# A change to a kernel

A Trainium2 kernel in raw Bass. Each change is traced through the code before it is run; then its result is given, and at the end why.

## The inputs

From the reference program:

~~~python
kernel_name = 'mk_macaron_d1_jaxref_r8_f149ac'
_drawn_inputs = setup_inputs
def setup_inputs(seed: int=0):
    np.random.seed(seed)
    _w = jnp.asarray
    def _L0_attn_setup():
        import jax, jax.numpy as jnp
        import numpy as np
        H = 512
        D = H // 4
        key = jax.random.key(seed)
        k1, k2, k3, k4, k5 = jax.random.split(key, 5)
        x = jax.random.normal(k1, (4, 512, H), dtype=jnp.float32)
        s_in = 1.0 / np.sqrt(H)
        Wqkv = jax.random.normal(k2, (H, 3 * D), dtype=jnp.float32) * s_in
        bqkv = jax.random.normal(k3, (3 * D,), dtype=jnp.float32) * 0.01
        Wo = jax.random.normal(k4, (D, H), dtype=jnp.float32) * (1.0 / np.sqrt(D))
        bo = jax.random.normal(k5, (H,), dtype=jnp.float32) * 0.01
        return {'x': x, 'Wqkv': Wqkv, 'bqkv': bqkv, 'Wo': Wo, 'bo': bo}
    _L0_attn_in = _L0_attn_setup()
    def _L0_ffn_setup():
        import jax, jax.numpy as jnp
        import numpy as np
        TOP_K = 2
        key = jax.random.key(seed)
        k0, k1, k2 = jax.random.split(key, 3)
        B, S, D, H, E = (4, 256, 512, 512, 8)
        sc = 1.0 / np.sqrt(D).astype(np.float32)
        x = jax.random.normal(k0, (B, S, D), dtype=jnp.float32)
        W_gate = jax.random.normal(k1, (D, E), dtype=jnp.float32) * sc
        b_gate = jnp.zeros((E,), dtype=jnp.float32)
        W_e = jax.random.normal(k2, (E, D, H), dtype=jnp.float32) * sc
        b_e = jnp.zeros((E, H), dtype=jnp.float32)
        return {'x': x, 'W_gate': W_gate, 'b_gate': b_gate, 'W_e': W_e, 'b_e': b_e}
    _L0_ffn_in = _L0_ffn_setup()
    _d = {'L0_attn_x': _L0_attn_in['x'], 'L0_attn_Wqkv': _L0_attn_in['Wqkv'], 'L0_attn_bqkv': _L0_attn_in['bqkv'], 'L0_attn_Wo': _L0_attn_in['Wo'], 'L0_attn_bo': _L0_attn_in['bo'], 'L0_ffn_W_gate': _L0_ffn_in['W_gate'], 'L0_ffn_b_gate': _L0_ffn_in['b_gate'], 'L0_ffn_W_e': _L0_ffn_in['W_e'], 'L0_ffn_b_e': _L0_ffn_in['b_e']}
    _x0 = _d['L0_attn_x']
    _d['L0_attn_x'] = jax.random.normal(jax.random.fold_in(jax.random.key(seed), 1), (4, 256, 512), dtype=_x0.dtype)
    del _x0
    return _d
def setup_inputs(seed=0):
    import zlib
    import numpy as np
    out = dict(_drawn_inputs(seed))
    spreads = {'L0_ffn_b_gate': (0.0, 0.1), 'L0_ffn_b_e': (0.0, 0.1)}
    factors = {'L0_attn_bqkv': 2.964, 'L0_attn_bo': 4.171}
    for name, (base, spread) in spreads.items():
        noise = np.random.default_rng([zlib.crc32(name.encode()), seed]).standard_normal(out[name].shape)
        drawn = base * np.exp(spread * noise) if base else spread * noise
        out[name] = jnp.asarray(drawn.astype(out[name].dtype))
    for name, factor in factors.items():
        out[name] = (out[name] * factor).astype(out[name].dtype)
    return out
~~~

## The kernel

This version passes the check below. Parts that the changes do not touch are left out, as marked.

~~~python
from contextlib import ExitStack
import concourse.bass as bass
from concourse import mybir
P = 128
ALU = mybir.AluOpType
ACT = mybir.ActivationFunctionType
F32 = mybir.dt.float32
F32R = mybir.dt.float32r
BF16 = mybir.dt.bfloat16
I32 = mybir.dt.int32
U32 = mybir.dt.uint32
AX_X = mybir.AxisListType.X
EPS = 1e-5
TOP_K = 2
def macaron_kernel(nc, x_in, w_qkv, b_qkv, w_o, b_o, w_gate, b_gate, w_e, b_e, out):
    B, S, H = x_in.shape
    E, _, HO = w_e.shape
    D = w_o.shape[0]
    T = B * S
    NT = T // P
    NC = H // P
    TB = S // P
    J = NT * TOP_K
    JB = TB * TOP_K
    NS = T * TOP_K // P + E - 1
    WE = NC * H
    SCALE = float(D) ** -0.5
    HALF_MEAN = 0.5 / TOP_K
    NO_PAIR = 2 * TOP_K * T
    assert S == 2 * P and D == P and HO == H and H == 512 and NT <= 8 and NT % 2 == 0
    assert T & (T - 1) == 0
    x_rows = x_in.rearrange("b s h -> (b s) h")
    out_rows = out.rearrange("b s h -> (b s) h")
    with ExitStack() as ctx:
        def sb(name, shape, dt=F32, at=ctx):
            return at.enter_context(nc.sbuf_tensor(name, shape, dt))
        def psum(name, shape):
            return ctx.enter_context(nc.psum_tensor(name, shape, F32))
        def sem(name):
            return ctx.enter_context(nc.semaphore(name))
# ... lines 41 to 50 stand in the diff
        with ExitStack() as loading:
# ... lines 52 to 62 stand in the diff
        mv = sb("mv", [P, MR, 2])
        var_eps = sb("var_eps", [P, MR])
        rstd = sb("rstd", [P, MR])
        neg_half = sb("neg_half", [P, TB])
        logit_t = sb("logit_t", [E, S])
        top = sb("top", [P, TB, 8])
        topi = sb("topi", [P, TB, 8], U32)
        topf = sb("topf", [P, TB, TOP_K])
        onehot = sb("onehot", [P, NT, TOP_K, E], BF16)
# ... lines 72 to 78 stand in the diff
        thresh = sb("thresh", [P, E, NT])
        part_id = sb("part_id", [P, 1])
        place_id = sb("place_id", [P, J])
        zeros_e = sb("zeros_e", [P, E])
        ntile = sb("ntile", [P, E])
        incl = sb("incl", [P, E])
        excl = sb("excl", [P, E])
        rank_f = sb("rank_f", [P, J])
        rank_u = sb("rank_u", [P, J], U32)
        slot_r = sb("slot_r", [P, J], U32)
        rank_t = sb("rank_t", [P, J], U32)
        start_t = sb("start_t", [P, J])
        slot_t = sb("slot_t", [P, J])
        place_lo = sb("place_lo", [P, NS])
        place = sb("place", [P, NS], U32)
# ... lines 94 to 99 stand in the diff
        pinv = sb("pinv", [P, TB])
        with ExitStack() as shared:
# ... lines 102 to 122 stand in the diff
            xt_lo = sb("xt_lo", [P, 2, H], F32R, at=shared)
# ... lines 124 to 131 stand in the diff
        v_ps = psum("v_ps", [P, 512])
        sp_ps = psum("sp_ps", [P, 512])
        g_ps = psum("g_ps", [P, 512])
        rk_ps = psum("rk_ps", [P, 512])
        y_ps = [y0_ps, qk_ps]
        be_ps = [y0_ps, qk_ps, v_ps, sp_ps]
        gate_ps = g_ps[0:E, 0:S]
# ... lines 139 to 145 stand in the diff
        be_in = sem("be_loaded")
        raw_in = [sem(f"raw_loaded{n}") for n in range(2 * E)]
        att_in = sem("attention_weights_loaded")
        const_made = sem("const_made")
        const_step = sem("const_step")
        be_done = sem("be_done")
        be_copied = sem("be_copied")
        be_copied_act = sem("be_copied_act")
        hi_made = sem("hi_made")
        lo_made_dve = sem("lo_made_dve")
# ... lines 156 to 160 left out
        xn_stored = [sem(f"xn_stored{s}") for s in range(NT)]
        tp_full = sem("tp_full")
# ... lines 163 to 166 left out
        logit_read = sem("logit_read")
        onehot_made = sem("onehot_made")
        rank_done = sem("rank_done")
        rank_read = sem("rank_read")
        in_tile_made = sem("in_tile_made")
        mark_made = sem("mark_made")
        row_made = sem("row_made")
        row_hot_made = sem("row_hot_made")
# ... lines 175 to 187 stand in the diff
        bo_added = sem("bo_added")
        qk_done = sem("qk_done")
        qk_copied = sem("qk_copied")
        v_done = sem("v_done")
        v_made = sem("v_made")
        score_done = sem("score_done")
        nmax_made = sem("nmax_made")
        prob_made = sem("prob_made")
        pt_done = sem("pt_done")
        pt_copied = sem("pt_copied")
        ot_done = sem("ot_done")
        ot_copied = sem("ot_copied")
        wo_done = sem("wo_done")
        x_att = sem("x_att")
# ... lines 202 to 216 stand in the diff
        def xn_at(n):
            s = xn_slot(n)
            return xn[:, s, :] if s < XN else xn_more[:, s - XN, :]
        def last_in_slot(n):
# ... lines 221 to 232 stand in the diff
            return w[:, n * (WE // 2):(n + 1) * (WE // 2)]
        def split_lo(eng, n, done):
# ... lines 235 to 241 stand in the diff
            return sum(1 for t in range(NS) if t % ring == s)
        block = ctx.enter_context(nc.Block())
        @block.sync
        def _(sp):
            for b in range(B):
                sp.dma_start(x[:, TB * b:TB * (b + 1), :],
                             x_rows[b * S:(b + 1) * S, :].rearrange("(t p) h -> p t h", p=P)
                             ).then_inc(x_in_sem[b], 16)
            for n in range(2 * E):
                if n >= AHEAD:
                    sp.wait_ge(hi_made, n - AHEAD + 1)
                rows = w_e[n // 2].rearrange("(c p) h -> p c h", p=P)
                sp.dma_start(half(raw, n).rearrange("p (c h) -> p c h", h=H),
                             rows[:, NC // 2 * (n % 2):NC // 2 * (n % 2 + 1), :]
                             ).then_inc(raw_in[n], 16)
            sp.wait_ge(gathered[XG - 1], 16)
            sp.dma_start(wqkv[:], w_qkv.rearrange("(c p) n -> p c n", p=P)).then_inc(att_in, 16)
            sp.dma_start(wo[:], w_o).then_inc(att_in, 16)
            sp.dma_start(bqk[:], b_qkv[0:2 * D].rearrange("(j d) -> d j", j=2),
# ... lines 261 to 291 stand in the diff
            steps = [0]
            def link(ins):
                steps[0] += 1
                ins.then_inc(const_step, 1)
                pool.wait_ge(const_step, steps[0])
            pool.memset(ones_row[:], 1.0).then_inc(const_made, 1)
            link(pool.memset(ident[:], 0.0))
            pool.affine_select(out=ident[:], in_=ident[:], compare_op=ALU.not_equal, fill=1.0, base=0,
                               pattern=[[-1, P]], channel_multiplier=1).then_inc(const_made, 1)
            pool.memset(neg_half[:], -0.5).then_inc(const_made, 1)
            pool.iota(iota_e[:], pattern=[[1, E]], base=0, channel_multiplier=0,
                      allow_small_or_imprecise_dtypes=True).then_inc(const_made, 1)
            link(pool.memset(ones[:], 1.0))
            pool.affine_select(out=before[:], in_=ones[:], compare_op=ALU.is_gt, fill=0.0, base=0,
                               pattern=[[1, P]], channel_multiplier=-1).then_inc(const_made, 1)
            pool.iota(iota_r[:], pattern=[[1, P]], base=0, channel_multiplier=0,
                      allow_small_or_imprecise_dtypes=True).then_inc(const_made, 1)
            pool.iota(iota_t[:], pattern=[[1, NS]], base=0, channel_multiplier=0,
                      allow_small_or_imprecise_dtypes=True).then_inc(const_made, 1)
            pool.iota(thresh[:], pattern=[[0, E], [P, NT]], base=0, channel_multiplier=0,
                      allow_small_or_imprecise_dtypes=True).then_inc(const_made, 1)
            pool.iota(part_id[:], pattern=[[0, 1]], base=0, channel_multiplier=1,
                      allow_small_or_imprecise_dtypes=True).then_inc(const_made, 1)
            pool.iota(place_id[:].rearrange("p (t k) -> p t k", k=TOP_K), pattern=[[P, NT], [T, TOP_K]],
# ... lines 316 to 321 stand in the diff
                pool.wait_ge(var_made, n // TB + 1)
                if n >= MR:
                    pool.wait_ge(xn_made, n - MR + TB)
                pool.tensor_tensor(rstd[:, s:s + TB], var_eps[:, s:s + TB], neg_half[:], ALU.pow
                                   ).then_inc(rstd_made, 1)
            def gather(f, t):
                if t >= XG:
                    pool.wait_ge(tp_full, use_no[(f"exp{f}", t - XG)] + 1)
                pool.indirect_dma_start(
                    out=xg[:, t % XG, :], out_offset=None, in_=xn_dram[f][:, :],
                    in_offset=bass.IndirectOffsetOnAxis(ap=tok[:, t:t + 1], axis=0)
                ).then_inc(gathered[t % XG], 16)
            def scatter(f, t):
                pool.wait_ge(yrow_made, f * NS + t + 1)
                pool.indirect_dma_start(
                    out=z_dram[f][:, :], out_offset=bass.IndirectOffsetOnAxis(ap=place[:, t:t + 1], axis=0),
                    in_=yrow[:, t % YB, :], in_offset=None, bounds_check=TOP_K * T - 1, oob_is_err=False
                ).then_inc(scattered[t % YB], 16)
            def experts(f):
                pool.wait_ge(tok_made, f + 1)
                for s in range(NT):
                    pool.wait_ge(xn_stored[s], 16 * stores_from(s, len(norms) if f else NT))
                for t in range(XG):
                    gather(f, t)
                for t in range(NS):
# ... lines 347 to 355 stand in the diff
                    pool.wait_ge(xn_made, norm_no[("att", i)] + 1)
# ... lines 357 to 363 stand in the diff
            for n in POOL_HALVES:
                split_lo(pool, n, lo_made_pool)
            experts(0)
            pool.wait_ge(att_in, 16 * ATT_LOADS)
            deviations("att", 0)
            attention_input(1)
            add_bo(0)
            add_bo(1)
# ... lines 372 to 378 stand in the diff
                    deviations("att", b + 2)
# ... lines 380 to 385 stand in the diff
            act.dma_start(wg[:], w_gate.rearrange("(c p) e -> p c e", p=P)).then_inc(gate_in, 16)
            act.dma_start(bg[:], b_gate.rearrange("(e a) -> e a", a=1),
                          allow_slow_non_contiguous=True).then_inc(gate_in, 16)
            def split_hi(n):
                act.wait_ge(raw_in[n], 16)
                act.activation(half(whi, n), half(raw, n), ACT.Copy).then_inc(hi_made, 1)
            def store_xn(f, i):
# ... lines 393 to 396 left out
            def copy_gate(f, b):
                for i in range(TB * b, TB * (b + 1)):
                    n = use_no[(f"g{f}", i)]
# ... lines 400 to 402 left out
                    act.wait_ge(tp_full, n + 1)
# ... lines 404 to 412 left out
            def copy_att(b):
                for i in range(TB * b, TB * (b + 1)):
                    n = use_no[("att", i)]
                    if b:
                        act.wait_ge(v_done, b)
                    act.wait_ge(tp_full, n + 1)
# ... lines 419 to 421 left out
            def mark_partition(f):
                act.wait_ge(in_tile_made, f + 1)
                act.activation(mark[:, 0, :, :], in_tile[:], ACT.Identity, scale=part_id[:]
                               ).then_inc(mark_made, 1)
            def experts(f):
                n0 = use_no[(f"exp{f}", 0)]
                def hi_rows(t, full, done):
                    act.wait_ge(tp_full, full)
                    if done is not None:
                        act.wait_ge(exp_done, done)
                    act.activation(xt_hi[:, t % 2, :], tp_ps[(n0 + t) % 2][:], ACT.Copy
                                   ).then_inc(tp_copied, 1)
                def relu(t, made, sent):
                    act.wait_ge(ypre_made, made)
                    if sent is not None:
                        act.wait_ge(scattered[t % YB], sent)
                    act.activation(yrow[:, t % YB, :], ypre[:, t % 2, :], ACT.Relu,
                                   scale=HALF_MEAN).then_inc(yrow_made, 1)
                def sent(t):
                    return 16 * (f * slot_uses(YB, t % YB) + t // YB)
                def tile(t):
                    if t + 1 < NS:
                        hi_rows(t + 1, n0 + t + 2, f * NS + t or None)
                    relu(t, f * NS + t + 1, sent(t) or None)
                hi_rows(0, n0 + 1, None)
                for t in range(HEAD + STEP):
                    tile(t)
                with act.Fori(1, LOOPS) as r:
                    for j in range(STEP):
                        t = HEAD + j
                        hi_rows(t + 1, r * STEP + (n0 + t + 2), r * STEP + (f * NS + t))
                        relu(t, r * STEP + (f * NS + t + 1), r * (16 * STEP // YB) + sent(t))
# ... lines 454 to 466 left out
                    act.wait_ge(x_att, TB * b)
                for q in range(TB):
                    act.activation(prob[:, q, :], sp_ps[:, q * S:(q + 1) * S], ACT.Exp,
                                   bias=nmax[:, q:q + 1], scale=SCALE,
                                   accum_out=psumrow[:, q:q + 1]).then_inc(prob_made, 1)
            act.wait_ge(gate_in, 32)
            for b in range(B):
# ... lines 474 to 483 stand in the diff
                split_hi(n)
            for e in BE_ACT:
                act.wait_ge(be_done, e + 1)
                act.activation(be_bc[:, e * H:(e + 1) * H], be_ps[e % len(be_ps)][:], ACT.Copy
                               ).then_inc(be_copied_act, 1)
            experts(0)
            act.wait_ge(att_in, 16 * ATT_LOADS)
            copy_att(0)
            copy_qk(0)
# ... lines 493 to 498 stand in the diff
                if b + 1 < B:
                    copy_qk(b + 1)
                act.wait_ge(pt_done, b + 1)
                if b:
                    act.wait_ge(ot_done, b)
                act.activation(pt[:].rearrange("p t s -> p (t s)"), sp_ps[:], ACT.Copy
                               ).then_inc(pt_copied, 1)
# ... lines 506 to 515 left out
        def _(pe):
            def warm_up(n, bank=rk_ps):
                for _ in range(n):
                    pe.matmul(bank[:], ones[:], ones[:].unsqueeze(1).broadcast_to([P, 4, P]),
                              start=True, stop=True)
            def broadcast_be(e):
                if e >= len(be_ps):
                    pe.wait_ge(be_copied, e - len(be_ps) + 1)
                pe.matmul(be_ps[e % len(be_ps)][:], ones_row[:], be_bc[0:1, e * H:(e + 1) * H],
                          start=True, stop=True).then_inc(be_done, 1)
            def transpose_xn(kind, b):
                for i in range(TB * b, TB * (b + 1)):
                    n, m = use_no[(kind, i)], norm_no[(kind, i)]
                    pe.wait_ge(xn_made, m + 1)
                    if n >= 2:
                        if n - 2 in exp_uses:
                            pe.wait_ge(xt_made, exp_uses[n - 2] + 1)
                        else:
                            pe.wait_ge(tp_copied, n - 1)
                    for c in range(NC):
# ... lines 536 to 542 stand in the diff
                    pe.wait_ge(logit_read, f * B + b)
                for c in range(NC):
                    last = pe.matmul(gate_ps, wg[:, c, :], xt_gate[:, c, :],
                                     start=(c == 0), stop=(c == NC - 1))
                last.then_inc(gate_done, 1)
            def transpose_logits(f, b):
                pe.wait_ge(gate_copied, f * B + b + 1)
                for i in range(TB):
                    last = pe.transpose(logit_ps[:, i, :], logit_t[:, i * P:(i + 1) * P], ident[0:E, 0:E])
                last.then_inc(logit_done, 1)
            def count(f, b):
# ... lines 554 to 556 left out
                elif f:
                    pe.wait_ge(rank_read, B + 1)
                for i in range(TB * b, TB * (b + 1)):
                    for k in range(TOP_K):
                        pe.matmul(rank[:, i, :], before[:], onehot[:, i, k, :],
                                  start=(i == 0 and k == 0), stop=False, skip_group_check=True)
                        rest = onehot[:, i, k, :].unsqueeze(1).broadcast_to([P, NT - i, E])
                        last = pe.matmul(rank[:, i + 1:NT + 1, :], ones[:], rest,
                                         start=False, stop=(i == NT - 1 and k == TOP_K - 1),
                                         skip_group_check=True)
                last.then_inc(rank_done, 1)
            def token_list(f):
                pe.wait_ge(mark_made, 2 * (f + 1))
                for j in range(J):
                    if j % JB == 0:
                        pe.wait_ge(row_hot_made, (f * J + j) // JB + 1)
                    last = pe.matmul(list_ps, row_hot[:, j, :], mark[:, :, j, :],
                                     start=(j == 0), stop=(j == J - 1))
                last.then_inc(list_done, 1)
                warm_up(WARM[f])
            def experts(f):
                n0 = use_no[(f"exp{f}", 0)]
                def transposes(t, landed, free_sem, free):
                    pe.wait_ge(gathered[t % XG], landed)
                    pe.wait_ge(free_sem, free)
                    for c in range(NC):
                        last = pe.transpose(tp_ps[(n0 + t) % 2][:, c * P:(c + 1) * P],
                                            xg[:, t % XG, c * P:(c + 1) * P], ident[:])
                    last.then_inc(tp_full, 1)
                def product(t, tile_no, copied, made, read):
                    e = pe.value_load(eid[0:1, bass.ds(tile_no, 1)], min_val=0, max_val=E - 1)
# ... lines 588 to 591 left out
                    for rows, w in ((xt_hi, whi), (xt_hi, wlo), (xt_lo, whi)):
                        if rows is xt_lo:
                            pe.wait_ge(xt_made, made)
                        for c in range(NC):
                            last = pe.matmul(y_ps[t % 2][:], rows[:, t % 2, c * P:(c + 1) * P],
                                             w[:, bass.ds(e * WE + c * H, H)],
                                             start=(n == 0), stop=(n == 3 * NC - 1))
                            n += 1
                    last.then_inc(exp_done, 1)
                def landed(t):
                    return 16 * (f * slot_uses(XG, t % XG) + t // XG + 1)
# ... lines 603 to 611 left out
                if f == 0:
                    warm_up(WARM_SPLIT)
                    pe.wait_ge(lo_made_dve, len(DVE_HALVES))
# ... lines 615 to 617 left out
                for t in range(HEAD):
                    tile(t)
                with pe.Fori(0, LOOPS) as r:
                    for j in range(STEP):
                        t = HEAD + j
                        transposes(t + 1, r * (16 * STEP // XG) + landed(t + 1), xt_made,
                                   r * STEP + (f * NS + t))
                        product(t, r * STEP + t, r * STEP + (n0 + t + 1), r * STEP + (f * NS + t + 1),
                                r * STEP + (f * NS + t - 1))
                for t in range(REST, NS):
                    tile(t)
            def project_qk(b):
                pe.wait_ge(tp_copied, use_no[("att", TB * (b + 1) - 1)] + 1)
# ... lines 631 to 679 left out
            pe.wait_ge(const_made, CONSTS)
# ... lines 681 to 683 left out
            for _ in range(2):
                broadcast_be(biases.pop(0))
            for b in range(B):
                transpose_xn("g0", b)
                if b:
                    transpose_logits(0, b - 1)
                broadcast_be(biases.pop(0))
# ... lines 691 to 695 left out
            broadcast_be(biases.pop(0))
            transpose_logits(0, B - 1)
            count(0, B - 1)
            broadcast_be(biases.pop(0))
# ... lines 700 to 704 left out
            transpose_xn("att", 0)
# ... lines 706 to 708 left out
            for b in range(B):
                if b + 1 < B:
                    transpose_xn("att", b + 1)
# ... lines 712 to 722 left out
                if b:
                    transpose_xn("g1", b - 1)
# ... lines 725 to 730 left out
            transpose_xn("g1", B - 1)
# ... lines 732 to 738 left out
        def _(dve):
# ... lines 740 to 744 left out
            def link(ins):
                dve.wait_ge(dve_step, step(ins))
            def copy_be(e):
                dve.wait_ge(be_done, e + 1)
                dve.tensor_copy(be_bc[:, e * H:(e + 1) * H], be_ps[e % len(be_ps)][:]).then_inc(be_copied, 1)
            def moments(kind, b):
                n = norm_no[(kind, TB * b)]
                s = n % MR
                read = []
                for i in range(TB):
                    if (kind, b) == ("att", 0):
                        add_z(0, i)
                        dve.wait_ge(x_ffn, i + 1)
# ... lines 758 to 764 left out
                dve.tensor_scalar(var_eps[:, s:s + TB], mv[:, s:s + TB, 1], EPS, None,
                                  ALU.add).then_inc(var_made, 1)
            def normalise(kind, b):
                for i in range(TB * b, TB * (b + 1)):
                    n = norm_no[(kind, i)]
                    s = n % MR
                    if last_in_slot(n) is not None:
                        dve.wait_ge(tp_full, use_no[norms[last_in_slot(n)]] + 1)
# ... lines 773 to 775 left out
                    dve.tensor_scalar(xn_at(n), x[:, i, :], mv[:, s, 0:1], rstd[:, s:s + 1],
                                      ALU.subtract, ALU.mult).then_inc(xn_made, 1)
            def choose(f, b):
# ... lines 779 to 788 left out
                link(dve.tensor_copy(topf[:], topi[:, :, 0:TOP_K]))
                dve.tensor_tensor(onehot[:, TB * b:TB * (b + 1), :, :],
                                  iota_e[:].unsqueeze(1).unsqueeze(1).broadcast_to([P, TB, TOP_K, E]),
                                  topf[:].unsqueeze(3).broadcast_to([P, TB, TOP_K, E]),
# ... lines 793 to 795 left out
            def pick_rank(f, b):
                tiles = slice(TB * b, TB * (b + 1))
                dve.wait_ge(rank_done, f * B + b + 1)
                dve.tensor_tensor(picked[:, tiles], onehot[:, tiles],
                                  rank[:, tiles, :].unsqueeze(2).broadcast_to([P, TB, TOP_K, E]),
                                  ALU.mult).then_inc(rank_read, 1)
            def sum_rank(b):
                tiles = slice(TB * b, TB * (b + 1))
                return dve.tensor_reduce(rank_f[:, pair_columns(b)],
                                         picked[:, tiles].rearrange("p t k e -> p (t k) e"), AX_X, ALU.add)
# ... lines 806 to 813 left out
            def split_rank(f, b):
                pick_rank(f, b)
                dve.wait_ge(rank_read, f * (B + 1) + b + 1)
                link(sum_rank(b))
                link(rank_to_int(b))
                rank_row(b).then_inc(row_made, 1)
                step(rank_tile(b))
            def row_hots(f, b):
                dve.wait_ge(row_made, f * B + b + 1)
                dve.tensor_tensor(row_hot[:, pair_columns(b), :],
                                  iota_r[:].unsqueeze(1).broadcast_to([P, JB, P]),
                                  slot_r[:, pair_columns(b)].unsqueeze(2).broadcast_to([P, JB, P]),
                                  ALU.is_equal).then_inc(row_hot_made, 1)
            def tile_experts(f):
                link(dve.tensor_tensor(passed[:], iota_t[0:1, :].unsqueeze(2).broadcast_to([1, NS, E]),
# ... lines 829 to 834 stand in the diff
                                  thresh[:], ALU.is_gt).then_inc(rank_read, 1)
                dve.wait_ge(rank_read, (f + 1) * (B + 1))
                rank_step = step(sum_rank(B - 1))
                tile_step = step(dve.tensor_reduce(ntile[:], above[:], AX_X, ALU.add))
                dve.wait_ge(dve_step, rank_step)
                rank_step = step(rank_to_int(B - 1))
                dve.wait_ge(dve_step, tile_step)
                tile_step = step(dve.tensor_tensor_scan(incl[:], ntile[:], zeros_e[:], 0.0, ALU.add, ALU.add))
# ... lines 843 to 845 left out
                tile_step = step(dve.tensor_tensor(excl[:], incl[:], ntile[:], ALU.subtract))
                rank_step = step(rank_tile(B - 1))
                dve.wait_ge(dve_step, tile_step)
                link(dve.tensor_tensor(picked[:], onehot[:], excl[:].unsqueeze(1).unsqueeze(1)
                                       .broadcast_to([P, NT, TOP_K, E]), ALU.mult))
                link(dve.tensor_reduce(start_t[:], picked[:].rearrange("p t k e -> p (t k) e"), AX_X, ALU.add))
                link(dve.tensor_tensor(slot_t[:], start_t[:], rank_t[:], ALU.add))
                dve.tensor_tensor(in_tile[:], iota_t[:].unsqueeze(1).broadcast_to([P, J, NS]),
                                  slot_t[:].unsqueeze(2).broadcast_to([P, J, NS]), ALU.is_equal
                                  ).then_inc(in_tile_made, 1)
                dve.wait_ge(in_tile_made, f + 1)
                dve.tensor_tensor(mark[:, 1, :, :], in_tile[:],
                                  place_id[:].unsqueeze(2).broadcast_to([P, J, NS]),
                                  ALU.mult).then_inc(mark_made, 1)
# ... lines 860 to 863 left out
                link(dve.tensor_scalar(place_lo[:], list_ps[:, 0, :], float(NO_PAIR), None, ALU.add))
                link(dve.tensor_tensor(place[:], list_ps[:, 1, :], place_lo[:], ALU.add))
                dve.tensor_single_scalar(tok[:], place[:], T - 1, ALU.bitwise_and).then_inc(tok_made, 1)
                if f:
                    tile_experts(f)
                for n in halves_left:
                    split_lo(dve, n, lo_made_dve)
            def experts(f):
                n0 = use_no[(f"exp{f}", 0)]
# ... lines 873 to 876 left out
                def bias(t, tile_no, done, used):
                    e = dve.value_load(eid[0:1, bass.ds(tile_no, 1)], min_val=0, max_val=E - 1)
                    dve.wait_ge(exp_done, done)
                    if used is not None:
                        dve.wait_ge(yrow_made, used)
                    dve.tensor_tensor(ypre[:, t % 2, :], y_ps[t % 2][:],
                                      be_bc[:, bass.ds(e * H, H)], ALU.add).then_inc(ypre_made, 1)
# ... lines 884 to 889 left out
                for t in range(HEAD):
                    tile(t)
                with dve.Fori(0, LOOPS) as r:
                    for j in range(STEP):
                        t = HEAD + j
                        lo_rows(t + 1, r * STEP + (n0 + t + 2))
                        bias(t, r * STEP + t, r * STEP + (f * NS + t + 1), r * STEP + (f * NS + t - 1))
                for t in range(REST, NS):
                    tile(t)
            def add_z(f, i):
# ... lines 900 to 917 stand in the diff
                    add_z(0, i)
                dve.wait_ge(x_ffn, TB * (b + 1))
            def add_bv(b):
                dve.wait_ge(v_done, b + 1)
                if b >= 2:
                    dve.wait_ge(ot_done, b - 1)
                dve.tensor_tensor(v_ring[b % 2][:], v_ps[:, 0:TB * D].rearrange("p (t d) -> p t d", t=TB),
                                  bv_bc[:].unsqueeze(1).broadcast_to([P, TB, D]), ALU.add
                                  ).then_inc(v_made, 1)
            biases = [e for e in range(E) if e not in BE_ACT]
            for b in range(B):
                dve.wait_ge(x_in_sem[b], 16)
                moments("g0", b)
                if b:
                    normalise("g0", b - 1)
            normalise("g0", B - 1)
            for _ in range(2):
# ... lines 935 to 940 stand in the diff
                    split_rank(0, b - 1)
                choose(0, b)
                if b + 1 < B:
                    split_lo(dve, todo.pop(0), lo_made_dve)
                if b:
                    row_hots(0, b - 1)
            route(0, todo)
            experts(0)
            moments("att", 0)
            normalise("att", 0)
            add_z_batch(1)
# ... lines 952 to 957 stand in the diff
                if b:
                    dve.wait_ge(prob_made, TB * b)
                link(dve.tensor_reduce(smax[:], sp_ps[:].rearrange("p (q k) -> p q k", q=TB), AX_X, ALU.max))
                dve.tensor_scalar(nmax[:], smax[:], -SCALE, None, ALU.mult).then_inc(nmax_made, 1)
                if b:
                    dve.wait_ge(x_att, TB * b)
                    moments("g1", b - 1)
                if b + 2 < B:
                    add_z_batch(b + 2)
                if b:
                    normalise("g1", b - 1)
                if b + 2 < B:
                    moments("att", b + 2)
                if b + 1 < B:
                    add_bv(b + 1)
                if b + 2 < B:
                    normalise("att", b + 2)
# ... lines 975 to 980 left out
                link(dve.reciprocal(pinv[:], psumrow[:]))
                for q in range(TB):
# ... lines 983 to 985 left out
                    dve.scalar_tensor_tensor(out=x[:, i, :], in0=y_ps[q][:], scalar=pinv[:, q:q + 1],
                                             in1=x[:, i, :], op0=ALU.mult, op1=ALU.add).then_inc(x_att, 1)
            dve.wait_ge(x_att, TB * B)
            moments("g1", B - 1)
            normalise("g1", B - 1)
# ... lines 991 to 998 left out
            for i in range(NT):
# ... lines 1000 to 1002 left out
def kernel(**inputs):
# ... lines 1004 to 1009 left out
    for name in _INS:
        a = _np.ascontiguousarray(inputs[name])
        arrays[f"in_{name}_dram"] = a
        args.append(nc.dram_tensor(f"in_{name}_dram", a.shape, _mybir.dt.from_np(a.dtype),
                                   kind="ExternalInput").ap())
    out = nc.dram_tensor("out_0_dram", inputs['L0_attn_x'].shape, _mybir.dt.float32,
                         kind="ExternalOutput").ap()
# ... lines 1017 to 1019 left out
~~~

## The check

Each version is built for the chip and then run in the instruction-level simulator with its race detector on. The run must end, and the outputs must be finite and agree with the reference within bounds. A version can fail by a data race, a semaphore race, a deadlock, NaN or inf, wrong values, a read of memory that it has not written, or a refusal by the build. The simulator fills memory that was never written with NaN and refuses most reads of bytes that still belong to an earlier tile.

## Change 1, to the kernel above

~~~diff
--- before.py
+++ after.py
@@ -41,10 +41,9 @@
         xn_dram = [nc.dram_tensor(f"xn_dram{f}", [T, H], F32, kind="Internal") for f in range(2)]
         z_dram = [nc.dram_tensor(f"z_dram{f}", [TOP_K * T, H], F32, kind="Internal") for f in range(2)]
         XN = 4
-        XG = 4
-        YB = 4
+        XG = 3
+        YB = 3
         ZB = 2
-        ZT = 6
         MR = 8
         x = sb("x", [P, NT, H])
         whi = sb("whi", [P, E * WE], F32R)
@@ -52,11 +51,13 @@
             raw = sb("raw", [P, E * WE], at=loading)
         wlo = sb("wlo", [P, E * WE], F32R)
         be_bc = sb("be_bc", [P, E * H])
+        with ExitStack() as end:
+            z_mid = sb("z_mid", [P, 2, TOP_K, H], at=end)
         wqkv = sb("wqkv", [P, NC, 3 * D])
         wo = sb("wo", [P, H])
+        bo_bc = sb("bo_bc", [P, H])
         wg = sb("wg", [P, NC, E])
         bg = sb("bg", [E, 1])
-        bo_bc = sb("bo_bc", [P, H])
         bv_bc = sb("bv_bc", [P, D])
         bqk = sb("bqk", [P, 2])
         stats = sb("stats", [P, MR, 6])
@@ -72,7 +73,6 @@
         ident = sb("ident", [P, P])
         before = sb("before", [P, P], BF16)
         ones = sb("ones", [P, P], BF16)
-        ones_row = sb("ones_row", [1, P])
         iota_e = sb("iota_e", [P, E])
         iota_r = sb("iota_r", [P, P], BF16)
         iota_t = sb("iota_t", [P, NS])
@@ -94,6 +94,11 @@
         tok = sb("tok", [P, NS], U32)
         eid_f = sb("eid_f", [1, NS])
         eid = sb("eid", [1, NS], I32)
+        slot_tiles = sb("slot_tiles", [1, YB, -(-NS // YB)])
+        used = sb("used", [1, YB, -(-NS // YB)])
+        sent_all = sb("sent_all", [1, YB])
+        sent_f = sb("sent_f", [1, YB])
+        sent = sb("sent", [1, YB], I32)
         nmax = sb("nmax", [P, TB])
         smax = sb("smax", [P, TB])
         psumrow = sb("psumrow", [P, TB])
@@ -102,21 +107,22 @@
             xn = sb("xn", [P, XN, H], at=shared)
             xt_gate = sb("xt_gate", [P, NC, S], at=shared)
             with ExitStack() as part:
+                xn_more = sb("xn_more", [P, NT - XN, H], at=part)
+                ones_row = sb("ones_row", [1, P], at=part)
+                in_tile = sb("in_tile", [P, J, NS], at=part)
+                mark = sb("mark", [P, 2, J, NS], BF16, at=part)
+                row_hot = sb("row_hot", [P, J, P], BF16, at=part)
                 picked = sb("picked", [P, NT, TOP_K, E], at=part)
-                row_hot = sb("row_hot", [P, J, P], BF16, at=part)
-                mark = sb("mark", [P, 2, J, NS], BF16, at=part)
                 above = sb("above", [P, E, NT], at=part)
-                in_tile = sb("in_tile", [P, J, NS], at=part)
                 passed = sb("passed", [1, NS, E], at=part)
-                xn_more = sb("xn_more", [P, NT - XN, H], at=part)
             with ExitStack() as part:
-                z_att = sb("z_att", [P, ZB, TOP_K, H], at=part)
                 xt_att = sb("xt_att", [P, NC, S], at=part)
                 qk = sb("qk", [P, 2, S], at=part)
                 v_ring = [sb(f"v{i}", [P, TB, D], at=part) for i in range(2)]
                 prob = sb("prob", [P, TB, S], at=part)
                 pt = sb("pt", [P, TB, S], at=part)
                 ot = prob[:, 0, :]
+                z_rows = sb("z_rows", [P, ZB, TOP_K, H], at=part)
         with ExitStack() as shared:
             xg = sb("xg", [P, XG, H], at=shared)
             xt_hi = sb("xt_hi", [P, 2, H], F32R, at=shared)
@@ -124,8 +130,11 @@
             ypre = sb("ypre", [P, 2, H], at=shared)
             yrow = sb("yrow", [P, YB, H], at=shared)
         with ExitStack() as shared:
-            z_end = sb("z_end", [P, ZT, TOP_K, H], at=shared)
-        ZR = [z_att, z_end]
+            z_last = sb("z_last", [P, NT - 2 - ZB, TOP_K, H], at=shared)
+        def z_slot(f, i):
+            if f == 0 or i < ZB:
+                return z_rows[:, i % ZB, :, :]
+            return z_mid[:, i - ZB, :, :] if i < ZB + 2 else z_last[:, i - ZB - 2, :, :]
         tp_ps = [psum(f"tp_ps{i}", [P, 512]) for i in range(2)]
         y0_ps = psum("y0_ps", [P, 512])
         qk_ps = psum("qk_ps", [P, 512])
@@ -139,7 +148,7 @@
         logit_ps = g_ps[:, S:S + TB * E].rearrange("p (t e) -> p t e", e=E)
         rank = rk_ps[:, 0:(NT + 1) * E].rearrange("p (t e) -> p t e", e=E)
         list_ps = g_ps[:, 0:2 * NS].rearrange("p (a t) -> p a t", a=2)
-        CONSTS = 11
+        CONSTS = 12 + YB
         ATT_LOADS = 5
         x_in_sem = [sem(f"x_loaded{b}") for b in range(B)]
         gate_in = sem("gate_weights_loaded")
@@ -175,13 +184,14 @@
         list_done = sem("list_done")
         tok_made = sem("tok_made")
         eid_made = sem("eid_made")
+        sent_made = sem("sent_made")
         gathered = [sem(f"gathered{s}") for s in range(XG)]
         xt_made = sem("xt_made")
         exp_done = sem("exp_done")
         ypre_made = sem("ypre_made")
         yrow_made = sem("yrow_made")
         scattered = [sem(f"scattered{s}") for s in range(YB)]
-        z_in = [[sem(f"z_loaded{f}_{s}") for s in range((ZB, ZT)[f])] for f in range(2)]
+        z_in = [[sem(f"z_loaded{f}_{s}") for s in range((ZB, NT)[f])] for f in range(2)]
         z_first = [[sem(f"z_first{i}_{k}") for k in range(TOP_K)] for i in range(TB)]
         z_summed = sem("z_summed")
         x_ffn = sem("x_ffn")
@@ -202,15 +212,15 @@
         out_stored = sem("out_stored")
         def of(kind, b):
             return [(kind, i) for i in range(TB * b, TB * (b + 1))]
-        uses = [u for b in range(B) for u in of("g0", b)] + [("exp0", t) for t in range(NS)]
-        uses += of("att", 0)
+        tp_uses = [u for b in range(B) for u in of("g0", b)] + [("exp0", t) for t in range(NS)]
+        tp_uses += of("att", 0)
         norms = [u for b in range(B) for u in of("g0", b)] + of("att", 0) + of("att", 1)
         for b in range(B):
-            uses += (of("att", b + 1) if b + 1 < B else []) + (of("g1", b - 1) if b else [])
+            tp_uses += (of("att", b + 1) if b + 1 < B else []) + (of("g1", b - 1) if b else [])
             norms += (of("g1", b - 1) if b else []) + (of("att", b + 2) if b + 2 < B else [])
         norms += of("g1", B - 1)
-        uses += of("g1", B - 1) + [("exp1", t) for t in range(NS)]
-        use_no = {u: n for n, u in enumerate(uses)}
+        tp_uses += of("g1", B - 1) + [("exp1", t) for t in range(NS)]
+        use_no = {u: n for n, u in enumerate(tp_uses)}
         norm_no = {u: n for n, u in enumerate(norms)}
         def xn_slot(n):
             return n if n < NT else n % XN
@@ -221,12 +231,13 @@
             return next((m for m in range(n - 1, -1, -1) if xn_slot(m) == xn_slot(n)), None)
         def stores_from(s, upto):
             return sum(1 for n in range(upto) if xn_slot(n) == s and norms[n][0] != "att")
-        MARK_AT = 12
+        SUM_END = [3, 5, 7]
+        MARK_AT = 13
         WARM_SPLIT = 6
         WARM_ATT = 14
         WARM = [14, 10]
         AHEAD = 5
-        DVE_HALVES = [1, 3, 5, 11, 12, 13, 14, 15]
+        DVE_HALVES = [1, 3, 5, 7, 12, 13, 14, 15]
         POOL_HALVES = [n for n in range(2 * E) if n not in DVE_HALVES]
         BE_ACT = [E - 2, E - 1]
         def half(w, n):
@@ -235,7 +246,7 @@
             eng.wait_ge(hi_made, n + 1)
             eng.tensor_tensor(half(wlo, n), half(raw, n), half(whi, n).bitcast(F32),
                               ALU.subtract).then_inc(done, 1)
-        HEAD, STEP = 2, 4
+        HEAD, STEP = 2, 6
         LOOPS = (NS - 1 - HEAD) // STEP
         REST = HEAD + LOOPS * STEP
         def slot_uses(ring, s):
@@ -261,31 +272,39 @@
                          allow_slow_non_contiguous=True).then_inc(att_in, 16)
             sp.dma_start(bv_bc[:], b_qkv[2 * D:3 * D].partition_broadcast(P)).then_inc(att_in, 16)
             sp.dma_start(bo_bc[:], b_o.partition_broadcast(P)).then_inc(att_in, 16)
+            def wait_scatters(f):
+                sp.wait_ge(sent_made, f + 1)
+                counts = [sp.value_load(sent[0:1, s:s + 1], min_val=16 * (T * TOP_K // P // YB),
+                                        max_val=16 * 2 * NS) for s in range(YB)]
+                for s in range(YB):
+                    sp.wait_ge(scattered[s], counts[s])
             def load_z(f, i):
-                ring = (ZB, ZT)[f]
-                if i == 0:
-                    for s in range(YB):
-                        sp.wait_ge(scattered[s], 16 * (f + 1) * slot_uses(YB, s))
-                if i >= ring:
-                    sp.wait_ge(x_ffn, f * NT + i - ring + 1)
+                ring = (ZB, NT)[f]
+                if f == 0 and i >= ZB:
+                    sp.wait_ge(x_ffn, i - ZB + 1)
+                if f and i == ZB + 2:
+                    sp.wait_ge(tp_full, len(tp_uses))
+                if f and i == ZB + 3:
+                    sp.wait_ge(exp_done, 2 * NS)
+                    sp.wait_ge(yrow_made, 2 * NS)
                 if f == 0 and i < TB:
                     for k in range(TOP_K):
-                        sp.dma_start(ZR[f][:, i % ring, k, :],
+                        sp.dma_start(z_slot(f, i)[:, k, :],
                                      z_dram[f].rearrange("(k t p) h -> k t p h", k=TOP_K, p=P)[k, i]
                                      ).then_inc(z_first[i][k], 16)
                     return
-                sp.dma_start(ZR[f][:, i % ring, :, :],
+                sp.dma_start(z_slot(f, i),
                              z_dram[f].rearrange("(k t p) h -> t p k h", k=TOP_K, p=P)[i]
                              ).then_inc(z_in[f][i % ring], 16)
-            for i in range(NT):
-                load_z(0, i)
-            for i in range(min(ZT, NT)):
-                load_z(1, i)
+            for f in range(2):
+                wait_scatters(f)
+                for i in range(NT):
+                    load_z(f, i)
             for i in range(NT):
                 sp.wait_ge(x_ffn, NT + i + 1)
                 sp.dma_start(out_rows[i * P:(i + 1) * P, :], x[:, i, :]).then_inc(out_stored, 16)
-                if i + ZT < NT:
-                    load_z(1, i + ZT)
+            for s in range(YB):
+                sp.wait_ge(scattered[s], 16 * 2 * slot_uses(YB, s))
             sp.wait_ge(out_stored, 16 * NT)
         @block.gpsimd
         def _(pool):
@@ -316,6 +335,10 @@
                       base=-NO_PAIR, channel_multiplier=0,
                       allow_small_or_imprecise_dtypes=True).then_inc(const_made, 1)
             pool.memset(zeros_e[:], 0.0).then_inc(const_made, 1)
+            for s in range(YB):
+                pool.memset(sent_all[:, s:s + 1], 16.0 * slot_uses(YB, s)).then_inc(const_made, 1)
+            pool.iota(slot_tiles[:], pattern=[[1, YB], [YB, -(-NS // YB)]], base=0, channel_multiplier=0,
+                      allow_small_or_imprecise_dtypes=True).then_inc(const_made, 1)
             def deviations(kind, b):
                 n = norm_no[(kind, TB * b)]
                 s = n % MR
@@ -347,9 +370,12 @@
                     if t + XG < NS:
                         gather(f, t + XG)
                     scatter(f, t)
-            def sum_z(i):
-                pool.wait_ge(z_in[0][i % ZB], 16 * (i // ZB))
-                z = ZR[0][:, i % ZB, :, :]
+            def sum_z(f, i):
+                if f:
+                    pool.wait_ge(z_in[1][i], 16)
+                else:
+                    pool.wait_ge(z_in[0][i % ZB], 16 * (i // ZB))
+                z = z_slot(f, i)
                 pool.tensor_tensor(z[:, 0, :], z[:, 0, :], z[:, 1, :], ALU.add).then_inc(z_summed, 1)
             def add_bo(b):
                 for i in range(TB * b, TB * (b + 1)):
@@ -357,7 +383,7 @@
                     pool.tensor_tensor(x[:, i, :], x[:, i, :], bo_bc[:], ALU.add).then_inc(bo_added, 1)
             def attention_input(b):
                 for i in range(TB * b, TB * (b + 1)):
-                    sum_z(i)
+                    sum_z(0, i)
                 deviations("att", b)
             for b in range(B):
                 deviations("g0", b)
@@ -372,7 +398,7 @@
             for b in range(B):
                 if b + 2 < B:
                     for i in range(TB * (b + 2), TB * (b + 3)):
-                        sum_z(i)
+                        sum_z(0, i)
                 if b:
                     deviations("g1", b - 1)
                 if b + 2 < B:
@@ -380,6 +406,8 @@
                     add_bo(b + 2)
             deviations("g1", B - 1)
             experts(1)
+            for i in SUM_END:
+                sum_z(1, i)
         @block.scalar
         def _(act):
             act.dma_start(be_bc[0:1, :], b_e.rearrange("(a e) h -> a (e h)", a=1)).then_inc(be_in, 16)
@@ -474,10 +502,10 @@
                 if b:
                     copy_logits(0, b - 1)
                 copy_gate(0, b)
-                for n in range(2 * b + 1 if b else 0, 2 * b + 3):
+                for n in range(2 * b + 2 if b else 0, 2 * b + 4):
                     split_hi(n)
             copy_logits(0, B - 1)
-            for n in range(2 * B + 1, MARK_AT):
+            for n in range(2 * B + 2, MARK_AT):
                 split_hi(n)
             mark_partition(0)
             for n in range(MARK_AT, 2 * E):
@@ -493,6 +521,9 @@
             for b in range(B):
                 if b + 1 < B:
                     copy_att(b + 1)
+                if b == 0:
+                    for s in range(YB):
+                        act.wait_ge(scattered[s], 16 * slot_uses(YB, s))
                 softmax(b)
                 if b >= 2:
                     copy_logits(1, b - 2)
@@ -536,7 +567,7 @@
                         last = pe.transpose(tp_ps[n % 2][:, c * P:(c + 1) * P],
                                             xn_at(m)[:, c * P:(c + 1) * P], ident[:])
                     last.then_inc(tp_full, 1)
-            exp_uses = {n: int(kind[-1]) * NS + t for n, (kind, t) in enumerate(uses) if kind[:3] == "exp"}
+            exp_uses = {n: int(kind[-1]) * NS + t for n, (kind, t) in enumerate(tp_uses) if kind[:3] == "exp"}
             def gate(f, b):
                 pe.wait_ge(tp_copied, use_no[(f"g{f}", TB * (b + 1) - 1)] + 1)
                 if f * B + b:
@@ -829,6 +860,15 @@
                                        incl[0:1, :].unsqueeze(1).broadcast_to([1, NS, E]), ALU.is_ge))
                 link(dve.tensor_reduce(eid_f[:], passed[:], AX_X, ALU.add))
                 dve.tensor_scalar(eid[:], eid_f[:], float(E - 1), None, ALU.min).then_inc(eid_made, 1)
+                link(dve.tensor_tensor(used[:], slot_tiles[:],
+                                       incl[0:1, E - 1:E].unsqueeze(2).broadcast_to([1, YB, -(-NS // YB)]),
+                                       ALU.is_lt))
+                link(dve.tensor_reduce(sent_f[:], used[:], AX_X, ALU.add))
+                if f == 0:
+                    dve.tensor_scalar(sent[:], sent_f[:], 16.0, None, ALU.mult).then_inc(sent_made, 1)
+                else:
+                    link(dve.tensor_scalar(sent_f[:], sent_f[:], 16.0, None, ALU.mult))
+                    dve.tensor_tensor(sent[:], sent_f[:], sent_all[:], ALU.add).then_inc(sent_made, 1)
             def route(f, halves_left):
                 pick_rank(f, B - 1)
                 dve.tensor_tensor(above[:], rank[:, NT, :].unsqueeze(2).broadcast_to([P, E, NT]),
@@ -900,18 +940,18 @@
                 if f == 0 and i < TB:
                     for k in range(TOP_K):
                         dve.wait_ge(z_first[i][k], 16)
-                        done = dve.tensor_tensor(x[:, i, :], x[:, i, :], ZR[0][:, i % ZB, k, :], ALU.add)
+                        done = dve.tensor_tensor(x[:, i, :], x[:, i, :], z_slot(0, i)[:, k, :], ALU.add)
                         if k + 1 < TOP_K:
                             link(done)
                     done.then_inc(x_ffn, 1)
-                elif f == 0:
-                    dve.wait_ge(z_summed, i - TB + 1)
-                    z = ZR[0][:, i % ZB, 0, :]
-                    dve.tensor_tensor(x[:, i, :], x[:, i, :], z, ALU.add).then_inc(x_ffn, 1)
+                elif f == 0 or i in SUM_END:
+                    dve.wait_ge(z_summed, NT - TB + SUM_END.index(i) + 1 if f else i - TB + 1)
+                    dve.tensor_tensor(x[:, i, :], x[:, i, :], z_slot(f, i)[:, 0, :], ALU.add
+                                      ).then_inc(x_ffn, 1)
                 else:
-                    dve.wait_ge(z_in[1][i % ZT], 16 * (i // ZT + 1))
-                    link(dve.tensor_tensor(x[:, i, :], x[:, i, :], ZR[1][:, i % ZT, 0, :], ALU.add))
-                    dve.tensor_tensor(x[:, i, :], x[:, i, :], ZR[1][:, i % ZT, 1, :], ALU.add
+                    dve.wait_ge(z_in[1][i], 16)
+                    link(dve.tensor_tensor(x[:, i, :], x[:, i, :], z_slot(1, i)[:, 0, :], ALU.add))
+                    dve.tensor_tensor(x[:, i, :], x[:, i, :], z_slot(1, i)[:, 1, :], ALU.add
                                       ).then_inc(x_ffn, 1)
             def add_z_batch(b):
                 for i in range(TB * b, TB * (b + 1)):
@@ -935,6 +975,7 @@
                 copy_be(biases.pop(0))
             dve.wait_ge(const_made, CONSTS)
             todo = list(DVE_HALVES)
+            split_lo(dve, todo.pop(0), lo_made_dve)
             for b in range(B):
                 copy_be(biases.pop(0))
                 if b:
@@ -952,6 +993,8 @@
             moments("att", 1)
             normalise("att", 1)
             dve.wait_ge(att_in, 16 * ATT_LOADS)
+            for s in range(YB):
+                dve.wait_ge(scattered[s], 16 * slot_uses(YB, s))
             add_bv(0)
             for b in range(B):
                 dve.wait_ge(score_done, b + 1)
~~~

### Trace

1. Hunks in order.
   - XG, YB 4→3; ZT goes.
   - `z_mid` (8192 B) laid under `wqkv`/`wo`; `bo_bc` moved behind them.
   - `ones_row` moved into the routing part.
   - New `slot_tiles`, `used`, `sent_all`, `sent_f`, `sent`.
   - Both parts reordered; `z_att` becomes `z_rows`, now last; `z_end` becomes `z_last` plus `z_slot`.
   - CONSTS = 12+YB; semaphore `sent_made`; `z_in[1]` has NT entries.
   - `uses` renamed `tp_uses`; SUM_END, MARK_AT 13, DVE_HALVES, STEP 6.
   - SP: `wait_scatters`, new `load_z`, tail waits. Pool: four new constant ops, `sum_z(f, i)`, a tail of sums. ACT: split ranges, scattered waits. DVE: `sent` computation, `add_z`, one early split, scattered waits.

2. Constants: T=1024, NT=8, NS=23, J=16, B=4, TB=2. LOOPS=(23-1-2)//6=3 and REST=20. PE runs t=0,1, then 2..19, then 20..22. ACT runs 0..7 statically, r=1,2 gives 8..19. STEP 6 is a multiple of both 2 and 3, so every `t % 2`, `t % XG`, `t % YB` stays fixed per j. `landed(3)` is 16*(3//3+1)=32; at r=1, t=9 the code gives 32+16*6//3=64, and 16*(9//3+1)=64. The relu step is also 32 per trip. The rings agree.

3. Can three slots deadlock? Pool at t issues `gather(f, t + XG)` after `tp_full` for t, then `scatter(f, t)` after relu t. PE transposes t+1 before product t, needing gather t+1, issued two trips or more earlier. Relu t needs scatter t-3, issued earlier. No cycle. Relu of t+3 waits for scatter t, so one scatter per slot semaphore is in flight. That meets the Trainium skill's DMA page, which warns against two DMAs sharing one semaphore.

4. Constants count: the Pool code makes ones_row, ident, neg_half, iota_e, before, iota_r, iota_t, thresh, part_id, place_id, zeros_e = 11 increments, then three memsets and one iota: 15 = 12+3. DVE waits for CONSTS before it reads `slot_tiles` or `sent_all`.

5. The `sent` numbers. `slot_tiles[s][m]` = s+3m, m up to 7; `is_lt` against `incl[E-1]`, the total of used tiles, then a sum. Totals run from 16 to 23. With 16, slots hold 6, 5, 5; the smallest is 80, which equals `min_val` 16*(16//3). Slot 2's m=7 is tile 23, never below 23. Shapes: [1,1]→[1,1,1]→[1,3,8], reduced to [1,3]. For f=1, `sent_all` adds 128, 128, 112. `link` orders each read after its write; `sent_made` is on the last op. The f=1 write of `sent` follows DVE's waits on f=0's z loads, issued after SP's value loads.

6. Is a partial scatter wait enough to read `z_dram[f]`? Used tiles are contiguous from 0. Later tiles have empty list rows, so `place` is NO_PAIR=4096, above `bounds_check` 2047, and their scatters write no row. Per slot, scatters are serial, so the count names exactly the used ones. Data is complete. The remaining doubt is a detector that treats a skipped scatter as touching the whole tensor; nothing printed says so.

7. Overlay map, bytes from the shared base. Common: `xn` 0–8192, `xt_gate` –12288.
   - Routing part: xn_more 12288–20480, ones_row –20992, in_tile –22464, mark –23936, row_hot –28032, picked –28544, above –28800, passed –29536.
   - Attention: xt_att –16384, qk –18432, v –20480, prob –22528, pt –24576, z_rows 24576–32768.
   - Experts: xg 0–6144, xt_hi –10240, xt_lo –14336, ypre –18432, yrow –24576.
   - z_last 0–16384.
   The top stays 32768, while 512 B of `ones_row` leaves persistent space and about 230 B come in. Space is not a problem.

8. Does `z_rows` collide with unused-tile work of experts(0)? It begins at 24576 where yrow ends; disjoint. It covers row_hot, picked, above, passed; all are read before `tok_made` or `sent_made`, and scattered ≥80 plus `sent_made` order SP behind them. ones_row is read only in `broadcast_be`, before the list matmuls.

9. SP no longer proves that all scatters have read yrow. Which attention writes fall there? v_ring, prob, pt. DVE waits `16 * slot_uses(YB, s)` on every slot before `add_bv(0)`; ACT does the same before `softmax(0)`, hence before pt. xt_att and qk lie on xt_lo and ypre; ACT has consumed the last `ypre_made`, which follows the last `exp_done`, and its own relu reads of ypre are covered by the chain from the last `yrow_made` through Pool's `rstd_made`, DVE's `xn_made` and PE's `tp_full` to ACT's wait in `copy_att(0)`. xn on xt_hi slot 0 (6144–8192) is written by DVE after its own last `exp_done` wait. Closed.

10. f=1 loads. i=0,1 go to z_rows after routing. i=2,3 go to z_mid over wqkv (6144 B) and wo (2048 B): `sent_made` ≥2 comes from DVE after `dve.wait_ge(x_att, TB * B)`, when the projections have been consumed. i=4 covers 0–4096, only xg, and waits `tp_full` = all. i=5 needs xg slot 2 and xt_hi; i=6 xt_hi and xt_lo; i=7 xt_lo and ypre. SP waits `exp_done` and `yrow_made` at 46 before i=5, so all readers have ended.

11. Sums: f=0 makes six `z_summed` increments (i=2..7); DVE in f=1 waits 7, 8, 9 for i=3, 5, 7. Pool does them in that order, each after `z_in[1][i]` ≥16. In f=0, slot reuse waits `x_ffn` i-1 and `z_in[0]` 16*(i//2). SP stores out only after x_ffn, and the tail still waits for every scatter.

12. Splits: ACT makes 0–3, 4–5, 6–7, 8–9, 10–12, mark, 13–15: each once, in order. DVE's added `split_lo` of half 1 needs hi_made 2, from ACT at b=0 after `copy_gate(0, 0)`. That needs PE's first transposes, which wait for xn already made. Later DVE pops 3, 5, 7 need 4, 6, 8, made at b=0, 1, 2. Pool's last half 11 needs 12, made before the mark. Halves 12–15 on DVE come after in_tile is made. No cycle.

13. Can f=1 routing writes hit live attention data? `picked` lies in z_rows, whose f=0 use ends on DVE at b=1. `row_hot` begins at 23936, so its first 640 B lie on the tail of pt. If `row_hots(1, 0)` ran inside the attention loop it would race with pt. That call stands in left-out lines, so the printed code does not decide it. in_tile and mark are written in `route(1, ...)`; the printed lines do not place that call either, though with `x` still being changed by the last batch it needs the final normalise first.

14. Name check: `sent` in ACT's experts is a local function; `used` in `bias` is a parameter; the tiles are used in SP and in `tile_experts` only. No printed line still names ZR, ZT or `uses`.

15. Weighing: no certain fault appears. The riskiest new access is attention writing over yrow while leftover scatters read it, closed by the added `wait_ge(scattered[s], ...)` loops on DVE and ACT. Open risks are a data race on `row_hot` against pt in unprinted order, and the detector's view of skipped scatters. The forecast is a pass.

Verdict before the run: it passes the check (chance of passing: 72 in 100).

### Result

The version failed with a data race.

~~~text
RaceCondition: Single-core race (core 0)
WRITE(row_hot) without proper synchronization with prior op READ(pt) which is PE instruction #692, but this WRITE is only synchronized with PE instructions through #686.
Prior Instruction I-2388 :  PE Matmult out=[dt.float32@sp_ps_set:[[512, 128], [1, 256]]] in=[dt.float32@pt_set+256:[[512, 128], [1, 256]], dt.float32@v1_set+128:[[256, 128], [1, 128]]] start_tensor_calc=False stop_tensor_calc=True tile_size=(128, 128) tile_position=(0, 0)  update:S[ot_done]++1
Current Instruction I-3988 : DVE TensorTensor wait:S[row_made]>=5 out=[dt.bfloat16@row_hot_set:[[2048, 128], [1, 512]]] in=[dt.bfloat16@iota_r_set:[[128, 128], [0, 4], [1, 128]], dt.uint32@slot_r_set:[[16, 128], [1, 4], [0, 128]]] op=AluOpType.is_equal  update:S[row_hot_made]++1
~~~

## Trying a fix

Step 13 of the trace found this fault. I-3988, waiting for row_made 5, is row_hots(1, 0), and I-2388 is the unfinished pt read, PE #692, against synchronization through #686. A repair must put row_hot wholly under z_rows; passed can fill the 640 bytes because it is written later.

~~~diff
--- before.py
+++ after.py
@@ -112,8 +112,8 @@
                 in_tile = sb("in_tile", [P, J, NS], at=part)
                 mark = sb("mark", [P, 2, J, NS], BF16, at=part)
+                passed = sb("passed", [1, NS, E], at=part)
                 row_hot = sb("row_hot", [P, J, P], BF16, at=part)
                 picked = sb("picked", [P, NT, TOP_K, E], at=part)
                 above = sb("above", [P, E, NT], at=part)
-                passed = sb("passed", [1, NS, E], at=part)
             with ExitStack() as part:
                 xt_att = sb("xt_att", [P, NC, S], at=part)
~~~

passed takes 23936 to 24672, row_hot 24672 to 28768, and picked and above end at 29536, so the total is unchanged. row_hot and picked then lie under z_rows, whose f=0 use DVE has already awaited through x_ffn. passed now overlaps pt and yrow; its accesses likely come after the final attention waits and before each experts phase. The main risk is a second fault in the untested experts(1) and z_mid loads. Chance of passing: 84 in 100.

The patched version passed the check.

The run confirms that the new order of `passed` and `row_hot` clears the reported pair, and that `experts(1)` and the `z_mid` loads of the second pass get through the check; the patched version was not run on a chip. It cures the fault and gives up no part of the change. "A repair must put row_hot wholly under z_rows" is too strong: a wait before the `row_hot` write for PE's `pt` reads of the last batch would also do. A wait for an earlier batch's reads would not, because ACT writes `pt` again for the next batch while `row_hot` must keep its data until `token_list(1)` reads it. "DVE has already awaited through x_ffn" rests partly on the left-out call of `row_hots(1, 0)`.

## Why change 1 failed

The rule that decides the case is in the Trainium skill's architecture page: engines run in parallel and are ordered by semaphores alone, so unsynchronised access to one memory is a real hazard. Before the change this pair needed no wait: `row_hot` lay at 12800–16896 under `z_att`, and `pt` at 30720–32768. A chip could corrupt the attention output; the failing version was not run on one.

The trace in hindsight. Step 13 found the exact pair and the right 640 B, then left it: "the printed code does not decide it". Step 15 listed it as an open risk and still forecast a pass, put at 72 in the verdict, which weighs an overlap with no printed wait too lightly.

The call itself is not printed, but the printed code made early routing the better reading. `row_hots` waits for `row_made`, which DVE itself increments. In the first pass `split_rank(0, b - 1)` and `row_hots(0, b - 1)` run batch by batch. In the attention loop ACT calls `copy_logits(1, b - 2)` right after `softmax(b)` and before it writes `pt`, so second-pass routing is interleaved with attention. The new layout lost a separation in bytes, which called for a wait that no hunk adds.

Step 8 treated `row_hot` as covered by `z_rows` and did not take up its first 640 B. The offsets in step 7 hold on recount, and moving `passed` in front of `row_hot` in the patched version was enough.

To carry over. When buffers overlaid in one region are reordered, list every new overlapping pair in bytes and name the wait, or the chain of waits through other engines, that orders each, in both directions and for every pass. A pair with no printed wait, in a loop that visibly interleaves the two phases, should be weighed as a race.
